# A change to a kernel

A Trainium2 kernel in raw Bass. Each change is traced through the code before it is run; then its result is given, and at the end why.

## The inputs

From the reference program:

~~~python
kernel_name = 'mk_gnn_resnorm_d4_gnn_r32_fb7b30'
~~~

The reference program's inputs, by name, type and shape:

~~~text
x: float32 [3125, 128]
src: int32 [103125]
dst: int32 [103125]
edge_attr_6: float32 [103125, 6]
edge_weight: float32 [103125]
L0_gnn_W1: float32 [128, 128]
L0_gnn_b1: float32 [128]
L0_gnn_W2: float32 [128, 128]
L0_gnn_b2: float32 [128]
L0_gnn_Wres: float32 [128, 128]
L0_gnn_bres: float32 [128]
L1_gnn_W1a: float32 [128, 128]
L1_gnn_b1a: float32 [128]
L1_gnn_W1b: float32 [128, 128]
L1_gnn_b1b: float32 [128]
L1_gnn_W2a: float32 [128, 128]
L1_gnn_b2a: float32 [128]
L1_gnn_W2b: float32 [128, 128]
L1_gnn_b2b: float32 [128]
L2_gnn_W: float32 [128, 128]
L2_gnn_bias: float32 [128]
L2_gnn_W_phi: float32 [128, 128]
L3_gnn_W: float32 [128, 128]
L3_gnn_b: float32 [128]
L3_gnn_We: float32 [6, 128]
L3_gnn_be: float32 [128]
~~~

## The kernel

This version passes the check below. Parts that the changes do not touch are left out, as marked.

~~~python
from contextlib import ExitStack
import concourse.bass as bass
from concourse import mybir
F32 = mybir.dt.float32
F16 = mybir.dt.float16
BF16 = mybir.dt.bfloat16
I32 = mybir.dt.int32
U32 = mybir.dt.uint32
ALU = mybir.AluOpType
ACT = mybir.ActivationFunctionType
AX = mybir.AxisListType.X
NODES = 3125
EDGES = 103125
D = 128
NP = 125
NC = NODES // NP
SLOTS = 64
PAIRS = (NC + 1) // 2
BT4 = 5
BLOCK = 256
WIN = BT4 * BLOCK
NBLK = BT4 * -(-(EDGES + SLOTS) // WIN)
FIND = 8
FINDS = -(-NC // FIND)
EP = NBLK * BLOCK
FE = 8
BATCH = 128 // FE
LO = NC + 1
UNITS = 15
SLOTS3 = 3
TPC = (NP + 1) // 2
UNITS_OF = (8, 7)
UNIT_AT = tuple(8 * u for u in range(UNITS_OF[0])) + tuple(TPC + 9 * u for u in range(UNITS_OF[1])) + (2 * TPC,)
STEP_AT = (0, 42, 84, 2 * TPC)
UNITS_TO = tuple(1 + max(u for u in range(UNITS) if UNIT_AT[u] < a) for a in STEP_AT[1:])
STEPS = len(STEP_AT) - 1
SUM_BANK = 7
LUMP_AT = (3, 5, 8, 10, 13)
LAST_BANK = 0
GRP = 4
GROUP_AT = (0, 4, 8, 12, 16, 20, 23, NC)
GROUPS = len(GROUP_AT) - 1
GCOL = GRP * NP
REC_AT = (0, 3, 6, 11, 16, 21, NC)
RECS = len(REC_AT) - 1
KCH = 5
W_KS = ((0, 12), (12, NC))
ROUNDS = 8
S8_REST = FE * (NC - BATCH)
EPS_LN = 1e-5
GAMMA = 0.1
EPS_STEP = 0.1
WEIGHT_MAX = 1000.0
X_MAX = 60.0
X_SCALE = 1024.0
L1_MAX = 1.0
TILES = EP // 128
ORDERED = -(-EDGES // 128)
ROUND_MAGIC = 1.5 * 2 ** 23
MID = NC // 2
def chunks_of(g):
    return GROUP_AT[g + 1] - GROUP_AT[g]
def groups_to(k):
    return sum(a < k for a in GROUP_AT[:-1])
def recs_to(k):
    return sum(a < k for a in REC_AT[:-1])
def layer_of(r):
    return [0, 1, 1, 2, 2, 2, 2, 3][r]
def build_program(nc, x, edge_pairs, edge_w, dst_blocks, edge_feats, w, out):
    ctx = ExitStack()
    with ctx:
        def sb(name, shape, dt=F32):
            return ctx.enter_context(nc.sbuf_tensor(name, shape, dt))
        def sem(name):
            return ctx.enter_context(nc.semaphore(name))
        count_mats = nc.dram_tensor("count_mats", (PAIRS, 2, 128, NC * NP), F16).ap()
        weight_mats = nc.dram_tensor("weight_mats", (PAIRS, 2, 128, NC * NP), F32).ap()
        inv_row = nc.dram_tensor("inv_row", (NC, NP), F32).ap()
        table = nc.dram_tensor("edge_table", (EP, 3), F32).ap()
        ps = ctx.enter_context(nc.psum_tensor("ps", [128, 8, 512], F32))
        ident = sb("ident", [128, 128])
        ident16 = sb("ident16", [128, 128], F16)
        x_buf = sb("x_buf", [128, PAIRS * 2 * NP])
        Xn = x_buf[0:NP, 0:NC * D].rearrange("p (c f) -> p c f", f=D)
        sum0 = x_buf[:, :]
        XT = sb("XT", [D, NODES])
        parts_even = sb("parts_even", [NP, 2, NC, D], F16)
        S8 = sb("S8", [NP, NC, FE])
        dinv = sb("dinv", [NP, NC])
# ... lines 90 to 99 left out
        WT = {k: sb("sbT_" + k, [D, D]) for k in ("L1_W1b", "L1_W2b", "L2_W", "L2_Wphi")}
        RAW = ("L1_W1a", "L1_W2a") + tuple(WT)
# ... lines 102 to 106 left out
        own_chunk = sb("own_chunk", [128, BATCH])
        bcol = sb("bcol", [D, 3])
        brow = sb("brow", [128, 5, D])
        stats = sb("stats", [NP, 2, GRP, 6])
# ... lines 111 to 121 left out
        ARENA = 155520
        arena = sb("arena", [128, ARENA // 4])
        def at(off, parts, shape, dt=F32):
            size = 4 if dt in (F32, I32, U32) else 2
            n = 1
            for s in shape:
                n *= s
            assert off % 4 == 0 and off + n * size <= ARENA, (off, shape)
            v = arena[0:parts, off // 4:off // 4 + -(-n * size // 4)]
            if dt != F32:
                v = v.bitcast(dt)[:, 0:n]
            names = "abcde"[:len(shape)]
            if len(shape) > 1:
                v = v.rearrange(f"p ({' '.join(names)}) -> p {' '.join(names)}",
                                **{names[i]: shape[i] for i in range(1, len(shape))})
            return v
        blk_first = at(82000, NBLK // BT4, [BT4], I32)
        blk_firstf = at(82032, NBLK // BT4, [BT4])
        blk_ones = at(82064, NBLK // BT4, [1], F16)
        node_no = at(75000, NBLK // BT4, [128], F16)
        before = at(17000, NBLK // BT4, [BT4, 128], F16)
        win_i = at(20000, 128, [WIN], I32)
        win = at(26000, 128, [WIN + FINDS * FIND])
        found = at(32000, 128, [FINDS, FIND], U32)
        t_rows = at(51200, 128, [TILES, 3])
        t_pairs = at(61056, 128, [TILES, 2], I32)
        t_w = at(36000, 128, [TILES])
        sdw = at(54000, 128, [NC, SLOTS, 3])
        w_slots = at(0, NP, [NC, SLOTS])
        rec = [at(o, NP, [2 * NC + 1, SLOTS], F16) for o in (6400, 12928, 40000, 46528)]
        hiR, loR, w1R, w2R = (r_[:, 1:, :].rearrange("p (c z) s -> p c z s", z=2)[:, :, 0, :] for r_ in rec)
        cntR = at(100000, NP, [NC, SLOTS])
        REC_MAX = max(z - a for a, z in zip(REC_AT, REC_AT[1:]))
        hi32 = [at(o, NP, [REC_MAX, SLOTS - 1]) for o in (106400, 112664)]
        lo32 = at(111400, NP, [REC_MAX, SLOTS - 1])
        raw_w = at(108280, D, [len(RAW), D])
        here = at(88000, 128, [ORDERED], I32)
        after = at(91232, 128, [ORDERED], I32)
        STG_C = NC * 2 * NP
        stg_all = at(0, 128, [2, STG_C // 2 + STG_C])
        stg_c = [at(37500 * i, 128, [2, NC, NP], F16) for i in range(2)]
        stg_w = [at(37500 * i + 12500, 128, [2, NC, NP]) for i in range(2)]
        STEP_MAX = max(z - a for a, z in zip(STEP_AT, STEP_AT[1:]))
        hot_hi = [at(o, 128, [STEP_MAX, 128], F16) for o in (75000, 85752, 142816)]
        hot_lo = [at(96504 + 6552 * i, 128, [3, STEP_MAX, LO], F16) for i in range(STEPS)]
        iota_hi = at(116200, 128, [128], F16)
        iota_lo = at(116456, 128, [LO], F16)
        code_base = at(116600, 128, [1])
        hi_c, hi_cf = (at(116608, 128, shape, F16) for shape in ([PAIRS, 2 * TPC, 2], [2 * PAIRS, TPC, 2]))
        lo_c, lo_cf = (at(123160, 128, shape, F16) for shape in ([PAIRS, 2 * TPC, 2], [2 * PAIRS, TPC, 2]))
        w_c, w_cf = (at(129712, 128, shape, F16) for shape in ([PAIRS, 2 * TPC, 2, 2], [2 * PAIRS, TPC, 2, 2]))
        attrs = [at(147328 + 2048 * i, 128, [SLOTS, FE]) for i in range(3)]
        slot_no = at(153600, NP, [SLOTS])
        slot_used = at(153856, NP, [SLOTS])
        l1_max = at(154112, 128, [6])
        RING = 4
        ring_c = [at(25000 * i, 128, [GRP, NC, NP], F16) for i in range(RING)]
        ring_w = [at(50000 * (i // 2) + (24000 if i % 2 else 0), 128, [GRP, W_KS[i % 2][1] - W_KS[i % 2][0], NP])
                  for i in range(RING)]
        T1 = [at(100000 + 2000 * i, D, [GCOL]) for i in range(2)]
        T2 = [at(104000 + 2000 * i, D, [GCOL]) for i in range(2)]
        Y = [at(108000 + 2048 * i, NP, [GRP, D]) for i in range(2)]
        Z = [at(112096 + 2048 * i, NP, [GRP, D]) for i in range(2)]
        parts_odd = at(116192, NP, [2, NC, D], F16)
        Cn = at(128992, NP, [NC, D])
        inv_deg = at(128992, D, [GROUPS, GRP * D])
        S8T = at(143328, 128, [2, NP])
# ... lines 189 to 200 left out
        h_dram = nc.dram_tensor("h_rows", (NODES, D), F32).ap()
        def parts(r):
            return parts_odd if r % 2 else parts_even
        def rows32(r):
            if r % 2:
                return at(116192, NP, [NC, D])
            return parts_even[:, :, :, :].rearrange("p a c f -> p (a c f)").bitcast(F32).rearrange("p (c f) -> p c f", f=D)
        def record_bank(b, n):
            return ps[:, b % 4, 0:n * TPC] if b < 12 else ps[:, 6, (b - 12) * TPC:(b - 12 + n) * TPC]
        consts = sem("consts")
        x_in = sem("x_in")
# ... lines 212 to 297 left out
        SUMS_PAD = 11
        OUT_PAD = 4
        MATS_PAD = 16
        NO_UNITS = UNITS_OF[0]
        def by_mode(eng, fast, general):
            eng.wait_ge(mode_ok, 1)
            m = eng.value_load(mode[0:1, 0:1], min_val=0, max_val=384)
            with eng.If(m == 0):
                fast()
            with eng.Else():
                general()
        block = ctx.enter_context(nc.Block())
        @block.sync
        def _(sp):
# ... lines 312 to 319 left out
            for i, t in enumerate((here, after)):
                sp.dma_start(t, flat[i:i + 128 * ORDERED].rearrange("(p t) -> p t", p=128)).then_inc(order_in, 16)
            rows = x.rearrange("(p c) f -> p c f", c=NC)
            for a, z in ((0, 112), (112, NP)):
                sp.dma_start(Xn[a:z, :, :], rows[a:z]).then_inc(x_in, 16)
            for i, k in enumerate(("L0_b1", "L1_b1a", "L1_b2a")):
                sp.dma_start(bcol[:, i:i + 1], w[k].rearrange("(d o) -> d o", o=1),
                             allow_slow_non_contiguous=True).then_inc(w_in, 16)
            sp.wait_ge(consts, 2)
# ... lines 329 to 331 left out
            def store_out(g):
                q = GROUPS * (ROUNDS - 1) + g
                sp.wait_ge(y_ready, g + 1)
                n = chunks_of(g)
                sp.dma_start(out.rearrange("(p c) f -> p c f", c=NC)[:, GROUP_AT[g]:GROUP_AT[g] + n, :],
                             Z[q % 2][:, 0:n, :]).then_inc(y_out[g % 2], 16)
            def stores():
                for g in range(GROUPS):
                    store_out(g)
                sp.wait_ge(y_out[0], 16 * ((GROUPS + 1) // 2))
                sp.wait_ge(y_out[1], 16 * (GROUPS // 2))
            def general():
                sp.wait_ge(col_ok, 16)
                sp.dma_start(g_pairs, edge_pairs.rearrange("(p t) c -> p t c", t=TILES)).then_inc(g_in, 16)
                sp.dma_start(g_feats, edge_feats.rearrange("(p t) c -> p t c", t=TILES)).then_inc(g_in, 16)
                stores()
            def fast_loads():
# ... lines 349 to 358 left out
                with sp.Fori(0, PAIRS // 2) as h:
                    for i, odd in enumerate((1, 0)):
                        for j, n in enumerate((UNITS_OF[0], UNITS)):
                            sp.wait_ge(weights_out, 2 * UNITS * h + UNITS * (i + 1) + n + OUT_PAD)
                            sp.dma_start(two_counts[bass.ds(h, 1), i, j].rearrange("a p n -> p (a n)"),
                                         stg_c[odd][:, j].rearrange("p k n -> p (k n)")).then_inc(mats_out[odd], 16)
                            sp.dma_start(two_weights[bass.ds(h, 1), i, j].rearrange("a p n -> p (a n)"),
                                         stg_w[odd][:, j].rearrange("p k n -> p (k n)")).then_inc(mats_out[odd], 16)
                def load(i):
                    r, g, m = items[i]
                    n, cs = chunks_of(g), slice(GROUP_AT[g] + 1, GROUP_AT[g + 1] + 1)
                    slot = (i + RING // 2) % RING
                    if layer_of(r) == 2:
                        a, z = (NP * k for k in W_KS[m])
                        sp.dma_start(ring_w[slot][:, 0:n, :, :].rearrange("p c k n -> p c (k n)"),
                                     weight_mats.rearrange("a j p n -> (a j) p n")[cs, :, a:z].rearrange("c p n -> p c n")).then_inc(slot_in[i % RING], 16)
                    else:
                        sp.dma_start(ring_c[slot][:, 0:n, :, :].rearrange("p c k n -> p c (k n)"),
                                     count_mats.rearrange("a j p n -> (a j) p n")[cs].rearrange("c p n -> p c n")).then_inc(slot_in[i % RING], 16)
# ... lines 378 to 387 left out
                sp.dma_start(inv_deg[:, 0:full, 0:GCOL],
                             row[:, 0:full * GCOL].rearrange("o (g n) -> o g n", n=GCOL).to_broadcast([D, full, GCOL])).then_inc(inv_in, 16)
                for g in range(full, GROUPS):
                    a, z = NP * GROUP_AT[g], NP * GROUP_AT[g + 1]
                    sp.dma_start(inv_deg[:, g, 0:z - a], row[:, a:z].to_broadcast([D, z - a])).then_inc(inv_in, 16)
                sp.wait_ge(mats_out[last % 2], 64 * (PAIRS // 2 + 1) + MATS_PAD)
                sp.wait_ge(sum0_out, PAIRS + 1)
# ... lines 395 to 400 left out
            by_mode(sp, fast_loads, general)
        @block.gpsimd
        def _(pool):
            nc.gpsimd.iota(node_no, [[NC, 128]], base=-(NODES // 2), channel_multiplier=0,
                           allow_small_or_imprecise_dtypes=True)
            nc.gpsimd.memset(blk_ones, 1.0).then_inc(node_no_ok, 1)
            nc.gpsimd.memset(ident[:, :], 0.0)
            nc.gpsimd.memset(eps_col[:, :], EPS_LN)
            nc.gpsimd.memset(one_col[:, :], 1.0)
            nc.gpsimd.iota(dval[:, :], [[1, FINDS * FIND]], base=0, channel_multiplier=NC,
                           allow_small_or_imprecise_dtypes=True)
            nc.gpsimd.iota(dmid[:, :], [[1, NC]], base=-MID, channel_multiplier=NC,
                           allow_small_or_imprecise_dtypes=True)
            nc.gpsimd.memset(magic_col[:, 0:1], ROUND_MAGIC)
            nc.gpsimd.memset(magic_col[:, 1:2], -ROUND_MAGIC)
            nc.gpsimd.iota(win[:, WIN:], [[1, FINDS * FIND]], base=0, channel_multiplier=NC,
                           allow_small_or_imprecise_dtypes=True)
            nc.gpsimd.iota(self_hi[:, :], [[0, NC]], base=0, channel_multiplier=1,
                           allow_small_or_imprecise_dtypes=True)
            nc.gpsimd.iota(self_lo[:, :], [[1, NC]], base=1, channel_multiplier=0,
                           allow_small_or_imprecise_dtypes=True)
            nc.gpsimd.memset(W8[:, :], 0.0).then_inc(consts, 1)
            pool.wait_ge(consts, 1)
            nc.gpsimd.affine_select(out=ident[:, :], in_=ident[:, :], compare_op=ALU.not_equal, fill=1.0,
                                    base=0, pattern=[[-1, 128]], channel_multiplier=1).then_inc(consts, 1)
            pool.wait_ge(blk_ok, 1)
            nc.gpsimd.indirect_dma_start(win_i, None, dst_blocks.rearrange("(a b) c -> a (b c)", b=BT4),
                                         bass.IndirectOffsetOnAxis(win_ati[:, :], 1)).then_inc(win_in, 16)
            table_v = table.rearrange("(a b) t -> a (b t)", b=SLOTS)
            pool.wait_ge(table_out, 16)
            for c in range(NC):
                if c % FIND == 0:
                    pool.wait_ge(ptr_ok, c // FIND + 1)
                nc.gpsimd.indirect_dma_start(sdw[:, c].rearrange("p s t -> p (s t)"), None, table_v,
                                             bass.IndirectOffsetOnAxis(ptr3[:, c:c + 1], 1)).then_inc(sd_in[recs_to(c + 1) - 1], 16)
            nc.gpsimd.iota(slot_no, [[1, SLOTS]], base=0, channel_multiplier=0,
                           allow_small_or_imprecise_dtypes=True)
            nc.gpsimd.iota(iota_hi, [[1, 128]], base=0, channel_multiplier=0,
                           allow_small_or_imprecise_dtypes=True)
            nc.gpsimd.iota(iota_lo, [[1, LO]], base=0, channel_multiplier=0,
                           allow_small_or_imprecise_dtypes=True).then_inc(iotas, 1)
            def general():
                pool.wait_ge(col_ok, 16)
                nc.gpsimd.iota(g_node, [[1, NC], [NC, NP]], base=0, channel_multiplier=0,
                               allow_small_or_imprecise_dtypes=True)
                nc.gpsimd.memset(g_zero, 0.0).then_inc(g_consts, 1)
                pool.wait_ge(g_in, 32)
                for r in range(ROUNDS):
                    if r:
                        pool.wait_ge(parts_ready, GROUPS * r)
                        pool.dma_start(h_dram.rearrange("(p c) f -> p c f", c=NC), g_rows).then_inc(g_stored, 16)
                        pool.wait_ge(g_stored, 16 * r)
                    with pool.Fori(0, TILES // 2) as i:
                        for j in range(2):
                            tile = TILES * r + 2 * i + j
                            pool.wait_ge(g_used, tile + TILES + 1)
                            nc.gpsimd.tensor_copy(g_idx[j], g_pairs[:, bass.ds(2 * i + j, 1), 0]).then_inc(g_idx_ok, 1)
                            pool.wait_ge(g_idx_ok, tile + 1)
                            pool.sem_inc(g_idx_seen, 1)
                            nc.gpsimd.indirect_dma_start(g_x[j], None, h_dram if r else x,
                                                         bass.IndirectOffsetOnAxis(g_idx[j], 0)).then_inc(g_x_in[j], 16)
            def fast():
                pool.wait_ge(rec_ok, RECS)
                nc.gpsimd.memset(stg_c[0][:, 0], 0.0).then_inc(blank_ok, 1)
                pool.wait_ge(sums_ok, UNITS * PAIRS + SUMS_PAD)
                feats_v = edge_feats.rearrange("(a b) t -> a (b t)", b=SLOTS)
                for c in range(NC):
                    if c >= 3:
                        pool.wait_ge(attrs_ok, c - 2)
                    nc.gpsimd.indirect_dma_start(attrs[c % 3].rearrange("p s t -> p (s t)"), None, feats_v,
                                                 bass.IndirectOffsetOnAxis(ptr8[:, c:c + 1], 1)).then_inc(attrs_in[c % 3], 16)
            by_mode(pool, fast, general)
        @block.vector
        def _(dve):
            v = nc.vector
            chain = [0]
            def link(ins):
                ins.then_inc(dve_chain, 1)
                chain[0] += 1
                dve.wait_ge(dve_chain, chain[0])
# ... lines 481 to 498 left out
            v.tensor_copy(eights[:, :].rearrange("p (c f) -> p c f", f=FE),
                          ident[0:FE, 0:FE].unsqueeze(1).to_broadcast([FE, BATCH, FE]))
            v.tensor_reduce(own_chunk[:, :], ident[:, :].rearrange("p (c f) -> p c f", f=FE), AX, ALU.add)
            v.memset(stats[:, :, :, :], 0.0)
# ... lines 503 to 527 left out
            def records(i):
# ... lines 529 to 532 left out
                cnt, wm = cntR[:, cs, :], w_slots[:, cs, :]
                link(v.tensor_tensor(cnt, sdw[0:NP, cs, :, 1], d_c[:, cs].to_broadcast([NP, n, SLOTS]), ALU.is_equal))
                v.tensor_tensor(wm, weight, cnt, ALU.mult)
                if i == RECS - 1:
# ... lines 537 to 556 left out
            for i, k in enumerate(("L1_W1a", "L1_W1b", "L1_W2a", "L1_W2b")):
                v.tensor_reduce(l1_max[:, i:i + 1], raw_w[:, RAW.index(k), :], AX, ALU.max, apply_absolute_value=True)
            v.tensor_reduce(l1_max[:, 4:5], bcol[:, 1:3], AX, ALU.max, apply_absolute_value=True)
            link(v.tensor_reduce(l1_max[0:1, 5:6], brow[0:1, 2, :], AX, ALU.max, apply_absolute_value=True))
            v.tensor_tensor(Wn["L0_Wres"][:, :], Wn["L0_Wres"][:, :], ident[:, :], ALU.add)
# ... lines 562 to 577 left out
            def degrees():
                link(v.tensor_scalar(inv_n[:, :], S8[:, :, 0], 1.0, None, ALU.max))
                link(v.reciprocal(inv_n[:, :], inv_n[:, :]))
                v.tensor_scalar(degr[:, :], S8[:, :, 1], 1.0, None, ALU.add).then_inc(deg_ok, 1)
            dve.wait_ge(flag_ps, 1)
            v.tensor_copy(mode[:, :], ps[0:1, SUM_BANK, 0:1]).then_inc(mode_ok, 1)
            degrees()
            def lower_x():
                v.scalar_tensor_tensor(parts_even[:, 1], Xn[:, :, :], X_SCALE, parts_even[:, 0], ALU.mult,
                                       ALU.subtract).then_inc(parts0_ok, 1)
            dve.wait_ge(round_ok, 1)
            lower_x()
            def produce(q, u, first=0):
                def code(cols, wide):
                    n = cols.shape[2]
                    return cols.rearrange("p q t j -> p (q t) j").unsqueeze(2).to_broadcast([128, n, wide // 2, 2])
                def numbers(row, n, wide):
                    return row.rearrange("p (a j) -> p a j", j=2).unsqueeze(1).to_broadcast([128, n, wide // 2, 2])
                t0, n = max(first, STEP_AT[u]), STEP_AT[u + 1] - max(first, STEP_AT[u])
                e = slice(t0 - STEP_AT[u], t0 - STEP_AT[u] + n)
                eq = hot_lo[u][:, 0, e, :]
                dve.wait_ge(sums_ok, UNITS * q + UNITS_TO[u] - UNITS + SUMS_PAD)
                v.tensor_tensor(eq.rearrange("p t (a j) -> p t a j", j=2), numbers(iota_lo, n, LO),
                                code(lo_c[:, bass.ds(q, 1), t0:t0 + n, :], LO), ALU.is_equal).then_inc(eq_ok, 1)
                v.tensor_tensor(hot_hi[u][:, e, :].rearrange("p t (a j) -> p t a j", j=2), numbers(iota_hi, n, 128),
                                code(hi_c[:, bass.ds(q, 1), t0:t0 + n, :], 128), ALU.is_equal)
                dve.wait_ge(eq_ok, STEPS * q + u + 1)
                both = w_c[:, bass.ds(q, 1), t0:t0 + n, :, :].rearrange("p q t k j -> p (q t k) j")
                v.tensor_tensor(hot_lo[u][:, 1:3, e, :].rearrange("p k t m -> p t k m"),
                                eq.unsqueeze(2).to_broadcast([128, n, 2, LO]),
                                both.unsqueeze(2).to_broadcast([128, 2 * n, LO // 2, 2]), ALU.mult).then_inc(hots_ok, 1)
            lns = [0]
            def layer_norm(dst, y, i, n):
                for c in range(n):
                    ins = v.bn_stats(stats[:, i, c, :], y[:, c, :])
                link(ins)
                for c in range(n):
                    ins = v.bn_aggr(mv[:, i, c, :], stats[:, i, c, :])
                ins.then_inc(var_ready, 1)
                lns[0] += 1
                dve.wait_ge(std_ready, lns[0])
                link(v.reciprocal(rstd[:, i, 0:n], std[:, i, 0:n]))
                for c in range(n):
                    ins = v.tensor_scalar(dst[:, c, :], y[:, c, :], mv[:, i, c, 0:1], rstd[:, i, c:c + 1],
                                          ALU.subtract, ALU.mult)
                return ins
            def split(r, g, n, src, general):
                if general:
                    if r and g == 0:
                        dve.wait_ge(g_stored, 16 * r)
                    v.tensor_copy(g_rows[:, GROUP_AT[g]:GROUP_AT[g] + n, :], src).then_inc(parts_ready, 1)
                    dve.wait_ge(parts_ready, GROUPS * r + g + 1)
                    return
                to = parts(r + 1)
                cs = slice(GROUP_AT[g], GROUP_AT[g] + n)
                link(v.tensor_copy(to[:, 0, cs, :], src))
                v.tensor_tensor(to[:, 1, cs, :], src, to[:, 0, cs, :], ALU.subtract).then_inc(parts_ready, 1)
            def scaled(r, g, n, src, z, scale, general):
                if general:
                    link(v.tensor_tensor(z, src, scale, ALU.mult))
                    split(r, g, n, z, True)
                else:
                    v.tensor_tensor(rows32(r + 1)[:, GROUP_AT[g]:GROUP_AT[g] + n, :], src, scale, ALU.mult).then_inc(parts_ready, 1)
            def first_sum(q, general):
                r, g = divmod(q, GROUPS)
                n = chunks_of(g) * NP
                if r == 0 and not general:
                    dve.sem_inc(t1_ready, 1)
                    return
                t1 = T1[q % 2][:, 0:n]
                xt = XT[:, NP * GROUP_AT[g]:NP * GROUP_AT[g] + n]
# ... lines 649 to 675 left out
            def finish(q, general):
# ... lines 677 to 681 left out
                pc = ps[0:NP, 4 + i, :].rearrange("p (c f) -> p c f", f=D)[:, 0:n, :]
                scale = dinv[:, cs].unsqueeze(2).to_broadcast([NP, n, D])
                def bias(k):
                    return brow[0:NP, k:k + 1, :].to_broadcast([NP, n, D])
                dve.wait_ge(s2_done, q + 1)
                if r == 0:
# ... lines 688 to 732 left out
            def moments_0(g):
# ... lines 734 to 736 left out
                dve.wait_ge(s2_done, g + 1)
                v.tensor_tensor(y, pc, brow[0:NP, 0:1, :].to_broadcast([NP, n, D]), ALU.add).then_inc(s2_read, 1)
                dve.wait_ge(s2_read, g + 1)
                for c in range(n):
# ... lines 741 to 746 left out
            def scales_0(g):
                i, n = g % 2, chunks_of(g)
                dve.wait_ge(std_ready, g + 1)
                link(v.reciprocal(rstd[:, i, 0:n], std[:, i, 0:n]))
                v.scalar_tensor_tensor(shift[:, i, 0:n], mv[:, i, 0:n, 0], -1.0, rstd[:, i, 0:n],
                                       ALU.mult, ALU.mult).then_inc(scale_ready, 1)
            def rest_0(g):
                cs = slice(GROUP_AT[g], GROUP_AT[g + 1])
                dve.wait_ge(v_ready, g + 1)
                link(v.tensor_copy(parts(1)[:, 0, cs, :], Xn[:, cs, :]))
                v.tensor_tensor(parts(1)[:, 1, cs, :], Xn[:, cs, :], parts(1)[:, 0, cs, :], ALU.subtract).then_inc(parts_ready, 1)
                dve.sem_inc(t1_ready, 1)
            def attributes(c):
                buf = attrs[c % 3][0:NP]
                link(v.tensor_scalar(slot_used, slot_no, S8[:, c, 0:1], None, ALU.is_lt))
                dve.wait_ge(attrs_in[c % 3], 16 * (c // 3 + 1))
                link(v.tensor_tensor(buf, buf, slot_used.unsqueeze(2).to_broadcast([NP, SLOTS, FE]), ALU.mult))
                v.tensor_reduce(S8[:, c, 2:FE], buf[:, :, 2:FE].rearrange("p s f -> p f s"), AX, ALU.add).then_inc(attrs_ok, 1)
            def spread_w8():
                v.tensor_tensor(W8_by_chunk, W8_rep[:, :].unsqueeze(1).to_broadcast([128, BATCH, D]),
                                own_chunk[:, :].unsqueeze(2).to_broadcast([128, BATCH, D]), ALU.mult).then_inc(w8_ok, 1)
            def fast():
                dve.wait_ge(iotas, 1)
                dve.wait_ge(col_ok, 4)
                dve.sem_inc(eq_ok, 1)
                dve.sem_inc(hots_ok, 1)
                for u in range(1, STEPS):
                    produce(0, u, TPC)
                dve.wait_ge(col_ok, 16)
                with dve.Fori(1, PAIRS) as q:
                    for u in range(STEPS):
                        produce(q, u)
                dve.wait_ge(sq_ok, 1)
                link(v.reciprocal(dinv[:, :], degr[:, :]))
                dve.wait_ge(xt0_ok, GROUPS)
                for g in range(GROUPS):
                    moments_0(g)
                    if g:
                        rest_0(g - 1)
                    scales_0(g)
                rest_0(GROUPS - 1)
                for q in range(GROUPS, ROUNDS * GROUPS):
                    first_sum(q, False)
                    finish(q, False)
                    if layer_of(q // GROUPS) == 2 and q - 3 * GROUPS < NC:
                        attributes(q - 3 * GROUPS)
                        if q - 3 * GROUPS == NC - 1:
                            dve.wait_ge(attrs_ok, NC)
                            spread_w8()
            def general():
# ... lines 797 to 800 left out
                def one_hots(a, m):
                    with dve.Fori(0, TILES // 2) as i:
                        for j in range(2):
                            tile = bass.ds(2 * i + j, 1)
                            dve.wait_ge(g_used, TILES * a + 2 * i + j + 1)
                            if a == 0:
                                v.tensor_copy(g_f8[j], g_feats[:, tile, :].rearrange("p a f -> p (a f)"))
                            v.tensor_scalar(g_hot[j], g_node, g_dst[:, tile], g_feats[:, tile, m],
                                            ALU.is_equal, ALU.mult).then_inc(g_hot_ok, 1)
                def take(a, n_part):
                    dve.wait_ge(g_used, TILES * (a + 1) + 2)
                    for g in range(GROUPS):
                        n = chunks_of(g) * NP
                        ins = v.tensor_copy(g_sum[0:n_part, NP * GROUP_AT[g]:NP * GROUP_AT[g] + n], ps[0:n_part, g, 0:n])
                    ins.then_inc(g_taken, 1)
                    dve.wait_ge(g_taken, a + 1)
# ... lines 817 to 833 left out
            def count_again(path):
                def run():
                    at_branch = chain[0], lns[0]
                    path()
                    chain[0], lns[0] = at_branch
                return run
            by_mode(dve, count_again(fast), count_again(general))
        @block.scalar
        def _(act):
# ... lines 843 to 848 left out
            for i, k in enumerate(("L0_b2", "L0_bres", "L1_b1b", "L1_b2b", "L2_bias")):
                act.dma_start(brow[:, i, :], w[k].rearrange("(o d) -> o d", o=1).to_broadcast([128, D])).then_inc(w_in, 16)
            def record_hi(i):
                cs, n = slice(REC_AT[i], REC_AT[i + 1]), REC_AT[i + 1] - REC_AT[i]
                whole = hi32[i % 2][:, 0:n, :]
                act.wait_ge(sd_in[i], 16 * n)
                s.activation(whole, sdw[0:NP, cs, 0:SLOTS - 1, 0], ACT.Identity, bias=magic_col[0:NP, 0:1],
                             scale=1.0 / NC).then_inc(rec_hi_chain, 1)
                act.wait_ge(rec_hi_chain, i + 1)
                s.activation(hiR[:, cs, 0:SLOTS - 1], whole, ACT.Identity, bias=magic_col[0:NP, 1:2]).then_inc(rec_hi_ok, 1)
# ... lines 859 to 867 left out
            def record_columns(b):
                g, k = divmod(b, 4)
                n = min(8, NC - 8 * g)
                act.wait_ge(col_ps, b + 1 if g < 3 else 16)
                src = record_bank(b, n).rearrange("p (c t) -> p c t", t=TPC).unsqueeze(3).to_broadcast([128, n, TPC, 2])
                cs = slice(8 * g + 1, 8 * g + 1 + n)
                if k == 1:
                    ins = s.activation(lo_cf[:, cs, :, :], src, ACT.Identity, bias=code_base, scale=1.0)
                else:
                    to = hi_cf[:, cs, :, :] if k == 0 else w_cf[:, cs, :, k - 2, :]
                    ins = s.activation(to, src, ACT.Copy)
                ins.then_inc(col_ok, 1)
            record_hi(3)
# ... lines 881 to 893 left out
            for b in range(8, 16):
                record_columns(b)
            def roots():
                act.wait_ge(deg_ok, 1)
                s.activation(degr[:, :], degr[:, :], ACT.Sqrt).then_inc(sq_ok, 1)
            def relu_bias(q):
                r, g = divmod(q, GROUPS)
                n = chunks_of(g) * NP
                act.wait_ge(s1_done, q + 1)
                if q >= 2:
                    act.wait_ge(s2_done, q - 1)
                s.activation(T2[q % 2][:, 0:n], ps[:, 2 + q % 2, 0:n], ACT.Relu,
                             bias=bcol[:, 0:1]).then_inc(t2_ready, 1)
            def columns(q):
                r, g = divmod(q, GROUPS)
                n = chunks_of(g) * NP
                act.wait_ge(s3_done, q + 1)
                s.activation(XT[:, NP * GROUP_AT[g]:NP * GROUP_AT[g] + n], ps[:, 6 + q % 2, 0:n], ACT.Copy).then_inc(xt_ready, 1)
            def fast():
                def sums_of(u, weight):
                    bank, n = 2 * (u % SLOTS3), UNIT_AT[u + 1] - UNIT_AT[u]
                    src = ps[:, bank:bank + 2, 0:2 * LO * n].rearrange("p b (t m) -> p m b t", m=2 * LO)
                    return src[:, LO * weight:LO * weight + NC]
                def leave(q, odd, u):
                    j = int(u >= UNITS_OF[0])
                    a, z = UNIT_AT[u] - TPC * j, UNIT_AT[u + 1] - TPC * j
                    by = int(z == TPC)
                    def halves(stg):
                        return stg[odd][:, j, :, by:by + NP - 1].rearrange("p k (h t) -> p k h t", h=2)[:, :, :, a - by:z - by]
                    act.wait_ge(sums_ok, UNITS * q + u + 1 + SUMS_PAD)
                    s.activation(halves(stg_c), sums_of(u, 0), ACT.Copy).then_inc(counts_out, 1)
                    s.activation(halves(stg_w), sums_of(u, 1), ACT.Copy).then_inc(weights_out, 1)
                def sum_out(q):
                    act.wait_ge(agg0_done, q + 3)
                    s.activation(sum0[:, bass.ds(q * (2 * NP), 2 * NP)], ps[:, SUM_BANK, 0:2 * NP], ACT.Copy,
                                 scale=1.0 / X_SCALE).then_inc(sum0_out, 1)
                def pair(q, odd, first=False):
                    if first:
                        act.wait_ge(mats_out[odd], MATS_PAD)
                    else:
                        act.wait_ge(mats_out[odd], 32 * q + (-16 if odd else MATS_PAD))
                    act.wait_ge(agg0_done, q + 1)
                    for u in range(NO_UNITS if first else 0, UNITS):
                        leave(q, odd, u)
                        if u == LUMP_AT[-1] and not first:
                            sum_out(q - 1)
                act.sem_inc(sum0_out, 1)
                pair(0, 0, first=True)
                roots()
                with act.Fori(1, PAIRS, 2) as q:
                    pair(q, 1)
                    pair(q + 1, 0)
                after_build(False)
            def general():
                roots()
                act.wait_ge(deg_ok, 2)
                s.activation(degr[:, :], degr[:, :], ACT.Sqrt).then_inc(sq_ok, 1)
                after_build(True)
            def after_build(general):
                def take_degrees(g):
                    n = chunks_of(g) * NP
                    act.wait_ge(rep_ps, g + 1)
                    s.activation(inv_deg[:, g, 0:n], ps[:, g % 2, 0:n], ACT.Copy).then_inc(rep_ok, 1)
# ... lines 957 to 1003 left out
        def _(pe):
# ... lines 1005 to 1026 left out
                    for j in range(2):
                        a = 2 * c + 1 - j
                        ins = t.matmul(record_bank(b, n)[:, i * TPC:i * TPC + TPC],
                                       rec[k][:, a:a + 2, :].rearrange("p c s -> p (c s)"),
                                       ident16[0:NP, (TPC - 1) * j:(TPC - 1) * j + TPC], start=(j == 0), stop=(j == 1))
                ins.then_inc(col_ps, 1)
            pe.wait_ge(ident_ok, 1)
            for b in range(4):
                record_rows(b)
            pe.wait_ge(w_in, 16 * 21)
            for i, k in enumerate(WT):
                t.transpose(ps[:, 4, i * D:i * D + D], raw_w[:, RAW.index(k), :], ident[:, :]).then_inc(wt_ps, 1)
            pe.wait_ge(w8_in, 1)
            pe.wait_ge(xt0_ok, GROUPS)
            t.matmul(ps[:, SUM_BANK, 0:D], eights[:, :], W8[:, :], start=True, stop=True).then_inc(w8_ps, 1)
            for b in range(4, 8):
                record_rows(b)
            pe.wait_ge(wt_copied, 3)
            for i in range(2):
                wb = WT[("L1_W1b", "L1_W2b")[i]]
                t.matmul(ps[:, 5, i * D:i * D + D], raw_w[:, i, :], wb[:, :], start=True, stop=True)
                ins = t.matmul(ps[0:NP, 5, 2 * D + i * D:3 * D + i * D], bcol[:, 1 + i:2 + i].to_broadcast([D, NP]),
                               wb[:, :], start=True, stop=True)
            ins.then_inc(fold_ps, 1)
            pe.wait_ge(flag_ok, 1)
            pe.wait_ge(w8_ok, 1)
            t.matmul(ps[0:1, SUM_BANK, 0:1], flags[:, 0:1], one_col[:, :], start=True, stop=True).then_inc(flag_ps, 1)
            for b in range(8, 16):
                record_rows(b)
            def product1(q, general=False):
                r, g = divmod(q, GROUPS)
                n = chunks_of(g)
                bank = 2 + q % 2
                if r == 0:
                    if q >= 2:
                        pe.wait_ge(t2_ready, q - 1)
                    if general:
                        pe.wait_ge(t1_ready, q + 1)
                    elif g == GROUPS - 1:
                        pe.wait_ge(sum0_out, PAIRS + 1)
                    rhs = T1[q % 2][:, 0:n * NP] if general else sum0[:, NP * (GROUP_AT[g] + 1):NP * (GROUP_AT[g] + 1 + n)]
                    t.matmul(ps[:, bank, 0:n * NP], Wn["L0_W1"][:, :], rhs, start=True, stop=True).then_inc(s1_done, 1)
                    return
                if layer_of(r) == 1:
                    return
                if q - 2 < 3 * GROUPS:
                    pe.wait_ge(t2_ready, GROUPS)
                elif q - 2 < 7 * GROUPS:
                    pe.wait_ge(s2_read, q - 1)
                if layer_of(r) == 2:
                    pe.wait_ge(t1_ready, q + 1)
                    for c in range(n):
                        ins = t.matmul(ps[0:NP, bank, c * D:c * D + D], T1[q % 2][:, c * NP:c * NP + NP],
                                       WT["L2_Wphi"][:, :], start=True, stop=True)
                    ins.then_inc(s1_done, 1)
                elif g == 0:
                    if not general:
                        pe.wait_ge(attrs_ok, NC)
                    flat = S8[:, :, :].rearrange("p c f -> p (c f)")
                    t.transpose(ps[:, bank, 0:NP], flat[:, 0:128], ident[0:NP, 0:NP])
                    t.transpose(ps[0:S8_REST, bank, NP:2 * NP], flat[:, 128:128 + S8_REST],
                                ident[0:NP, 0:NP]).then_inc(s8_ps, 1)
            def product2(q):
# ... lines 1090 to 1097 left out
                if r == 7:
                    pe.wait_ge(s8_ok, 1)
                    pe.wait_ge(w8_ok, 2)
                    for lo, hi, m in ((0, min(n, max(0, BATCH - GROUP_AT[g])), 0), (min(n, max(0, BATCH - GROUP_AT[g])), n, 1)):
                        if hi > lo:
                            rows, k = (128, GROUP_AT[g] + lo) if m == 0 else (S8_REST, GROUP_AT[g] + lo - BATCH)
                            t.matmul(ps[0:NP, 4 + q % 2, lo * D:hi * D], S8T[0:rows, m, :],
                                     W8_by_chunk[0:rows, k:k + hi - lo, :].rearrange("p c f -> p (c f)"),
                                     start=True, stop=False, skip_group_check=True)
                if layer_of(r) == 2:
# ... lines 1108 to 1124 left out
            def transposes(q):
                r, g = divmod(q, GROUPS)
                pe.wait_ge(v_ready, q + 1)
                if q >= 2:
                    pe.wait_ge(xt_ready, q - 1)
                for c in range(chunks_of(g)):
                    k = GROUP_AT[g] + c
                    src = Y[q % 2][:, c, :] if r == 1 else Cn[:, k, :] if 3 <= r < 6 else Xn[:, k, :]
                    ins = t.transpose(ps[:, 6 + q % 2, c * NP:c * NP + NP], src, ident[0:NP, 0:NP])
                ins.then_inc(s3_done, 1)
            def need_parts(r, g, k_end):
                if g == 0:
                    if r == 0:
                        pe.wait_ge(parts0_ok, 1)
                    else:
                        pe.wait_ge(parts_ready, GROUPS * (r - 1) + groups_to(k_end))
            def aggregate(q):
# ... lines 1142 to 1146 left out
                def count_steps(slot, k0, loop):
                    for kk in range(KCH):
                        k = k0 + kk
                        for j in range(2):
                            ks = bass.ds(k, 1) if loop else slice(k, k + 1)
                            rhs = slot[:, 0:chunks_of(g), ks, :].rearrange("p c a n -> p c (a n)")
                            lhs = xs[:, j, ks, :].rearrange("p a f -> p (a f)")
                            ins = t.matmul(o, lhs, rhs, start=(not loop and k == 0 and j == 0),
                                           stop=(not loop and k == NC - 1 and j == 1))
                    return ins
                def weight_steps(slot, m, ks):
                    for k in ks:
                        rhs = slot[:, 0:chunks_of(g), k - W_KS[m][0], :]
                        ins = t.matmul(o, xs[:, k, :], rhs, start=(k == 0), stop=(k == NC - 1))
                    return ins
                def earlier_1():
                    if q >= 1:
                        product1(q - 1)
                    if q == GROUPS:
                        transposes(q - 3)
                    if q >= 2 and (q - 2) // GROUPS < 7:
                        transposes(q - 2)
                def earlier_2():
                    if q >= 1:
                        product2(q - 1)
# ... lines 1172 to 1206 left out
            def spread_degrees(g):
                if g >= 2:
                    pe.wait_ge(rep_ok, g - 1)
                for c in range(chunks_of(g)):
                    k = GROUP_AT[g] + c
                    ins = t.matmul(ps[:, g % 2, c * NP:c * NP + NP], inv_n[:, k:k + 1].to_broadcast([NP, 128]),
                                   ident[0:NP, 0:NP], start=True, stop=True)
                ins.then_inc(rep_ps, 1)
            def fast():
# ... lines 1216 to 1221 left out
                def sum_counts(q, counts, ks):
                    o = ps[:, SUM_BANK, 0:2 * NP]
                    for k in ks:
                        if k == 0:
                            pe.wait_ge(sum0_out, q + 1)
                        for j in range(2):
                            ins = t.matmul(o, parts_even[:, j, k, :], counts[:, :, k, :],
                                           start=(k == 0 and j == 0), stop=(k == NC - 1 and j == 1),
                                           skip_group_check=True)
                        if k == NC - 1:
                            ins.then_inc(agg0_done, 1)
                def chunk(q, odd):
                    counts = (stg_all[0:NP, bass.ds((q + 1) % 2, 1), 0:STG_C // 2].bitcast(F16)
                              .rearrange("p a (j k t) -> p (a j) k t", j=2, k=NC))
                    for u in range(UNITS_OF[0], UNITS) if odd else range(0, UNITS_OF[0]):
                        if u == LUMP_AT[0]:
                            pe.wait_ge(counts_out, UNITS * q)
                        if u in LUMP_AT:
                            k0 = KCH * LUMP_AT.index(u)
                            sum_counts(q - 1, counts, range(k0, k0 + KCH))
                        pe.wait_ge(weights_out, UNITS * q + u - SLOTS3 + 1 + OUT_PAD)
                        bank = 2 * (u % SLOTS3)
                        for T in range(UNIT_AT[u], UNIT_AT[u + 1]):
                            step = sum(T >= a for a in STEP_AT) - 1
                            if T == STEP_AT[step] or T == TPC:
                                pe.wait_ge(hots_ok, STEPS * q + step + 1)
                            o, e = 2 * LO * (T - UNIT_AT[u]), T - STEP_AT[step]
                            for a, z in ((0, 2), (2, 3)):
                                for j in range(2):
                                    rows = slice(SLOTS * j, SLOTS * j + SLOTS)
                                    ins = t.matmul(ps[:, bank + j, o + (LO if a else 0):o + 2 * LO], hot_hi[step][rows, e, :],
                                                   hot_lo[step][rows, a:z, e, :],
                                                   start=(T == UNIT_AT[u] and not a), stop=False, skip_group_check=True)
                        ins.then_inc(sums_ok, 1)
                pe.wait_ge(parts0_ok, 1)
                pe.wait_ge(blank_ok, 1)
                with pe.Fori(0, PAIRS) as q:
                    chunk(q, 1)
                    with pe.If(q < PAIRS - 1):
                        chunk(q + 1, 0)
                def sum_last(ks):
                    counts = stg_c[(PAIRS - 1) % 2][0:NP]
                    for k in ks:
                        for j in range(2):
                            ins = t.matmul(ps[:, LAST_BANK, 0:2 * NP], parts_even[:, j, k, :], counts[:, :, k, :],
                                           start=(k == 0 and j == 0), stop=(k == NC - 1 and j == 1),
                                           skip_group_check=True)
                    if NC - 1 in ks:
                        ins.then_inc(agg0_done, 1)
                pe.wait_ge(counts_out, UNITS * PAIRS)
                pe.wait_ge(weights_out, UNITS * PAIRS + OUT_PAD)
                pe.wait_ge(sum0_out, PAIRS)
# ... lines 1274 to 1336 left out
_WEIGHTS = {
# ... lines 1338 to 1344 left out
def kernel(**inputs):
# ... lines 1346 to 1348 left out
    pad = EP - EDGES
    src, dst = np.asarray(inputs["src"]), np.asarray(inputs["dst"])
    src = np.concatenate([src, np.zeros(pad, src.dtype)])
    dst = np.concatenate([dst, np.full(pad, NODES, dst.dtype)])
    attr, weight = np.asarray(inputs["edge_attr_6"]), np.asarray(inputs["edge_weight"])
    feats = np.concatenate([np.ones((EDGES, 1), weight.dtype), weight[:, None], attr], axis=1)
    feats = np.concatenate([feats, np.zeros((pad, FE), weight.dtype)])
    arrays = {
        "x": np.ascontiguousarray(inputs["x"]),
        "edge_pairs": np.ascontiguousarray(np.stack([src, dst], axis=1)),
        "edge_w": np.ascontiguousarray(feats[:, 1]),
        "dst_blocks": np.ascontiguousarray(dst.reshape(NBLK, BLOCK)),
# ... lines 1361 to 1364 left out
    aps = {k: nc.dram_tensor("in_" + k, a.shape, mybir.dt.from_np(a.dtype), kind="ExternalInput").ap()
           for k, a in arrays.items()}
    out = nc.dram_tensor("out", (NODES, D), F32, kind="ExternalOutput").ap()
    build_program(nc, aps["x"], aps["edge_pairs"], aps["edge_w"], aps["dst_blocks"], aps["edge_feats"],
                  {k: aps[k] for k in _WEIGHTS}, out)
    r = run_bass_kernel_spmd(nc, [{"in_" + k: a for k, a in arrays.items()}], core_ids=[0])
    return r.results[0]["out"]
~~~

## The check

Each version is built for the chip and then run in the instruction-level simulator with its race detector on. The run must end, and the outputs must be finite and agree with the reference within bounds. A version can fail by a data race, a semaphore race, a deadlock, NaN or inf, wrong values, a read of memory that it has not written, or a refusal by the build. The simulator fills memory that was never written with NaN and refuses most reads of bytes that still belong to an earlier tile.

## Change 1, to the kernel above

~~~diff
--- before.py
+++ after.py
@@ -26,6 +26,7 @@
 FE = 8
 BATCH = 128 // FE
 LO = NC + 1
+HI = NP + 1
 UNITS = 15
 SLOTS3 = 3
 TPC = (NP + 1) // 2
@@ -162,9 +163,9 @@
         stg_c = [at(37500 * i, 128, [2, NC, NP], F16) for i in range(2)]
         stg_w = [at(37500 * i + 12500, 128, [2, NC, NP]) for i in range(2)]
         STEP_MAX = max(z - a for a, z in zip(STEP_AT, STEP_AT[1:]))
-        hot_hi = [at(o, 128, [STEP_MAX, 128], F16) for o in (75000, 85752, 142816)]
+        hot_hi = [at(o, 128, [STEP_MAX, HI], F16) for o in (75000, 85752, 142816)]
         hot_lo = [at(96504 + 6552 * i, 128, [3, STEP_MAX, LO], F16) for i in range(STEPS)]
-        iota_hi = at(116200, 128, [128], F16)
+        iota_hi = at(116200, 128, [HI], F16)
         iota_lo = at(116456, 128, [LO], F16)
         code_base = at(116600, 128, [1])
         hi_c, hi_cf = (at(116608, 128, shape, F16) for shape in ([PAIRS, 2 * TPC, 2], [2 * PAIRS, TPC, 2]))
@@ -435,7 +436,7 @@
                                              bass.IndirectOffsetOnAxis(ptr3[:, c:c + 1], 1)).then_inc(sd_in[recs_to(c + 1) - 1], 16)
             nc.gpsimd.iota(slot_no, [[1, SLOTS]], base=0, channel_multiplier=0,
                            allow_small_or_imprecise_dtypes=True)
-            nc.gpsimd.iota(iota_hi, [[1, 128]], base=0, channel_multiplier=0,
+            nc.gpsimd.iota(iota_hi, [[1, HI]], base=0, channel_multiplier=0,
                            allow_small_or_imprecise_dtypes=True)
             nc.gpsimd.iota(iota_lo, [[1, LO]], base=0, channel_multiplier=0,
                            allow_small_or_imprecise_dtypes=True).then_inc(iotas, 1)
@@ -599,8 +600,8 @@
                 dve.wait_ge(sums_ok, UNITS * q + UNITS_TO[u] - UNITS + SUMS_PAD)
                 v.tensor_tensor(eq.rearrange("p t (a j) -> p t a j", j=2), numbers(iota_lo, n, LO),
                                 code(lo_c[:, bass.ds(q, 1), t0:t0 + n, :], LO), ALU.is_equal).then_inc(eq_ok, 1)
-                v.tensor_tensor(hot_hi[u][:, e, :].rearrange("p t (a j) -> p t a j", j=2), numbers(iota_hi, n, 128),
-                                code(hi_c[:, bass.ds(q, 1), t0:t0 + n, :], 128), ALU.is_equal)
+                v.tensor_tensor(hot_hi[u][:, e, :].rearrange("p t (a j) -> p t a j", j=2), numbers(iota_hi, n, HI),
+                                code(hi_c[:, bass.ds(q, 1), t0:t0 + n, :], HI), ALU.is_equal)
                 dve.wait_ge(eq_ok, STEPS * q + u + 1)
                 both = w_c[:, bass.ds(q, 1), t0:t0 + n, :, :].rearrange("p q t k j -> p (q t k) j")
                 v.tensor_tensor(hot_lo[u][:, 1:3, e, :].rearrange("p k t m -> p t k m"),
@@ -912,14 +913,14 @@
             def fast():
                 def sums_of(u, weight):
                     bank, n = 2 * (u % SLOTS3), UNIT_AT[u + 1] - UNIT_AT[u]
-                    src = ps[:, bank:bank + 2, 0:2 * LO * n].rearrange("p b (t m) -> p m b t", m=2 * LO)
+                    src = ps[0:HI, bank:bank + 2, 0:2 * LO * n].rearrange("p b (t m) -> p m b t", m=2 * LO)
                     return src[:, LO * weight:LO * weight + NC]
                 def leave(q, odd, u):
                     j = int(u >= UNITS_OF[0])
                     a, z = UNIT_AT[u] - TPC * j, UNIT_AT[u + 1] - TPC * j
                     by = int(z == TPC)
                     def halves(stg):
-                        return stg[odd][:, j, :, by:by + NP - 1].rearrange("p k (h t) -> p k h t", h=2)[:, :, :, a - by:z - by]
+                        return stg[odd][0:HI, j, :, by:by + NP - 1].rearrange("p k (h t) -> p k h t", h=2)[:, :, :, a - by:z - by]
                     act.wait_ge(sums_ok, UNITS * q + u + 1 + SUMS_PAD)
                     s.activation(halves(stg_c), sums_of(u, 0), ACT.Copy).then_inc(counts_out, 1)
                     s.activation(halves(stg_w), sums_of(u, 1), ACT.Copy).then_inc(weights_out, 1)
@@ -1249,7 +1250,7 @@
                             for a, z in ((0, 2), (2, 3)):
                                 for j in range(2):
                                     rows = slice(SLOTS * j, SLOTS * j + SLOTS)
-                                    ins = t.matmul(ps[:, bank + j, o + (LO if a else 0):o + 2 * LO], hot_hi[step][rows, e, :],
+                                    ins = t.matmul(ps[0:HI, bank + j, o + (LO if a else 0):o + 2 * LO], hot_hi[step][rows, e, :],
                                                    hot_lo[step][rows, a:z, e, :],
                                                    start=(T == UNIT_AT[u] and not a), stop=False, skip_group_check=True)
                         ins.then_inc(sums_ok, 1)
~~~

### Trace

1. The hunks, in order.
   - H1 adds `HI = NP + 1`, which is 126.
   - H2 narrows `hot_hi` from [42, 128] to [42, 126] F16 and `iota_hi` from 128 to 126 columns. Offsets stay.
   - H3 makes the iota count HI.
   - H4 makes the VectorE `is_equal` in `produce` HI wide.
   - H5 makes `sums_of` read `ps[0:HI, ...]` in banks 0 to 5, and makes `halves` write `stg[odd][0:HI, j, ...]`, for both `stg_c` and `stg_w`.
   - H6 makes the one-hot matmul write `ps[0:HI, bank + j, ...]`.
   - No semaphore, wait or loop bound is altered.

2. Sizes (H1, H2). `STEP_AT` is (0, 42, 84, 126), so `STEP_MAX` is 42. One `hot_hi` holds 42·126·2 = 10584 bytes.
   - The first ends at 85584, below 85752. The second ends at 96336, below 96504, where `hot_lo` starts. The third ends at 153400, below `slot_no` at 153600.
   - `iota_hi` is 252 bytes at 116200, ending at 116452, below 116456.
   - 10584 and 252 are both multiples of 4, so the bitcast slice in `at` is exact.

3. The iota and the comparison (H3, H4). Is every column of `hot_hi` that is read also written? `numbers(iota_hi, n, HI)` views 126 columns as 63 pairs, and `code(..., HI)` broadcasts `wide // 2` = 63. The output `(a j)` with j=2 is also 63 by 2. The iota writes all 126 values before `.then_inc(iotas, 1)` on the last iota of the three, and `dve.wait_ge(iotas, 1)` stays. Rows are 252 bytes, still 4-byte steps. The code counts source blocks of NC nodes, 125 of them, so columns 0 to 124 hold everything needed and column 125 is spare. A code outside 0 to 125 simply matches no column.

4. First and last trips of `produce`. Trip q=0 runs u=1 and u=2 with `first` = 63: u=1 gives t0 = 63, n = 21, e = 21..42; u=2 gives t0 = 84, n = 42. Trip q=12 has n = 42 for all three steps. The matmul in `chunk(q, 1)` reads T from 63 to 125 for q=0, inside what was written, and `hots_ok` guards each step as before.

5. The matmul (H6). `hot_hi[step][rows, e, :]` now has 126 stationary columns, and the output is 126 partitions from partition 0. Are these legal and equal in count? Both are 126. The moving operand and the contraction of 64 rows are unchanged. `start` on the first tile of a unit clears the bits over the bank on all four quadrants, since the Trainium skill's PSUM page rounds the written partitions up to whole 32-partition quadrants. 126 rounds to 128, the same zero region. Later tiles use disjoint columns whose bits are clear, so they overwrite, and the `2:3` part accumulates nowhere, being at offset `LO`.
   - Correction: with `a == 0` the moving part has 2·LO columns from `o`, and with `a == 2` it has LO columns from `o + LO`. The second does add to the first on those columns, because their bits were just set. This is the high-plus-low weight sum and it is unaffected by the row count.

6. The evacuation (H5). `sums_of` and `halves` both have 126 partitions, so the shapes agree. The rows read are exactly the rows written by the matmul. The columns: for u=7, a = 56, z = 63, `by` = 1, giving columns 56..62 and 118..124; earlier units fill 0..55 and 62..117. All 125 columns are filled in partitions 0..125. Partitions 126 and 127 of `stg_c` and `stg_w` lose their only printed writer in the build loop, apart from `memset(stg_c[0][:, 0], 0.0)`.

7. Who reads partitions 126 and 127? The PE consumers: `counts` in `chunk` takes `stg_all[0:NP, ...]`, and `sum_last` takes `stg_c[...][0:NP]`. Those stop at 124. The stores on SP do not: `stg_c[odd][:, j].rearrange("p k n -> p (k n)")` and `stg_w[odd][:, j].rearrange(...)` take all 128 partitions, matching the 128 rows of `count_mats` and `weight_mats`. They were not narrowed.

8. Were those bytes written by anything earlier? Question: does an older arena tenant cover them in partitions 126 and 127?
   - `stg_c[1]` spans 37500..50000. Of the 128-partition views, `t_w` covers 36000..39240 (`NBLK` = 405, `TILES` = 810). `rec` at 40000 and 46528 has NP = 125 partitions. Thus 39240..50000 has no printed tenant there.
   - `stg_w[0]` spans 12500..37500. `before` at 17000 has 81 partitions, `rec` at 6400 and 12928 has 125, and `win_i` starts at 20000. Thus 12500..20000 in partitions 126 and 127 has none either.
   - `stg_w[1]` spans 50000..75000, with `t_rows` from 51200, so 50000..51200 is bare. `ring_c` and `ring_w` cover these ranges, but their loads come after the stores.
   - The views in left-out lines 189 to 200 and the left-out parts of `fast_loads` are not seen. The before version filled all 128 rows by ScalarE and, apart from the `memset` of `stg_c[0][:, 0]`, printed no other fill.

9. The first trip of the store loop: h=0, i=0, odd=1, j=0. SP waits `weights_out` ≥ 0 + 15 + 8 + 4 = 27. The preset of this semaphore is in a left-out line. After the wait it reads `stg_c[1][:, 0]`, bytes 37500..43750, in partitions 0..127. Bytes 39240..43750 of partitions 126 and 127 were never written, so the DMA reads the NaN fill. The next DMA reads `stg_w[1][:, 0]` from 50000, bare up to 51200 in those rows. A middle trip, h=3, meets the same bytes, still unwritten. The pair-0 stores in left-out lines may meet them earlier.

10. Does the bad data reach the result? `weight_steps` and `count_steps` multiply `slot` by `xs`, whose rows come from `parts(r)` or `rows32`, 125 partitions, so a matching `slot` must be cut to 125. That cut is in left-out lines of `aggregate`. Finite outputs are therefore likely; the trouble is the read itself, not the numbers.

11. Ordering. Narrower writes keep the same `counts_out`, `weights_out` and `mats_out` sequence, so every old pair of accesses stays ordered. Older tenants in rows 126 and 127 such as `sdw` and `t_rows` are waited for through `sd_in` and `table_out` before the records exist, well before a store.

12. Weighing. Space, shapes, accumulation and ordering close. One fault remains and is certain on every schedule: the 128-partition stores read rows 126 and 127 that nothing printed writes any more. The check lists a read of unwritten memory as a failure. The doubt is whether a plain DMA copy of such bytes, whose contents no matmul consumes, is refused; if tolerated, the version would pass. The forecast is a failure by the unwritten read, met at an early matrix store.

Verdict before the run: it reads memory that it has not written, or goes out of bounds (chance of passing: 30 in 100).

### Result

The version read memory that it had not written, or went out of bounds.

~~~text
RuntimeError: Attempt to read data for sbuf tensor arena (id: 51) accessed memory that's partially uninitialized
~~~

## Trying a fix

Steps 7 to 9 found this: the tensor `arena` in the message holds `stg_c` and `stg_w`, whose rows 126 and 127 the stores still read. The store that fails first is not named. A repair needs one row count, HI, for staging, DRAM matrices and rings, likely reaching left-out stores too.

~~~diff
--- before.py
+++ after.py
@@ -75,6 +75,6 @@
         def sem(name):
             return ctx.enter_context(nc.semaphore(name))
-        count_mats = nc.dram_tensor("count_mats", (PAIRS, 2, 128, NC * NP), F16).ap()
-        weight_mats = nc.dram_tensor("weight_mats", (PAIRS, 2, 128, NC * NP), F32).ap()
+        count_mats = nc.dram_tensor("count_mats", (PAIRS, 2, HI, NC * NP), F16).ap()
+        weight_mats = nc.dram_tensor("weight_mats", (PAIRS, 2, HI, NC * NP), F32).ap()
         inv_row = nc.dram_tensor("inv_row", (NC, NP), F32).ap()
         table = nc.dram_tensor("edge_table", (EP, 3), F32).ap()
@@ -161,6 +161,6 @@
         STG_C = NC * 2 * NP
         stg_all = at(0, 128, [2, STG_C // 2 + STG_C])
-        stg_c = [at(37500 * i, 128, [2, NC, NP], F16) for i in range(2)]
-        stg_w = [at(37500 * i + 12500, 128, [2, NC, NP]) for i in range(2)]
+        stg_c = [at(37500 * i, HI, [2, NC, NP], F16) for i in range(2)]
+        stg_w = [at(37500 * i + 12500, HI, [2, NC, NP]) for i in range(2)]
         STEP_MAX = max(z - a for a, z in zip(STEP_AT, STEP_AT[1:]))
         hot_hi = [at(o, 128, [STEP_MAX, HI], F16) for o in (75000, 85752, 142816)]
@@ -177,6 +177,6 @@
         l1_max = at(154112, 128, [6])
         RING = 4
-        ring_c = [at(25000 * i, 128, [GRP, NC, NP], F16) for i in range(RING)]
-        ring_w = [at(50000 * (i // 2) + (24000 if i % 2 else 0), 128, [GRP, W_KS[i % 2][1] - W_KS[i % 2][0], NP])
+        ring_c = [at(25000 * i, HI, [GRP, NC, NP], F16) for i in range(RING)]
+        ring_w = [at(50000 * (i // 2) + (24000 if i % 2 else 0), HI, [GRP, W_KS[i % 2][1] - W_KS[i % 2][0], NP])
                   for i in range(RING)]
         T1 = [at(100000 + 2000 * i, D, [GCOL]) for i in range(2)]
~~~

Stores that slice the staging views with `:` now read exactly the 126 rows that ScalarE fills, and loads fetch only stored rows into rings of equal height. Offsets, sizes per partition, waits and semaphore counts stay. The risk is a left-out line that names 128 rows or builds its own view of the matrices, which would give a shape mismatch or another unwritten read. Printed stores and loads all use open slices, so a pass is likely. Chance of passing: 82 in 100.

The patched version passed the check.

The pass confirms that unfilled rows were the fault. The patch cures it and keeps the whole change: waits and counts stand, and the stores send 126 rows. That the views reach left-out stores was a guess, which the pass supports but does not show. No hunk was tested alone, and the patched version was not run on a chip. Filling the two spare rows once, after the last use of the older tenants there and before the stores, would be another repair (not run).

## Why change 1 failed

The rule is the check's own: a DMA that copies bytes never written is refused, even where no product uses them. Before the change the printed writers of the staging, ScalarE and the `memset` of `stg_c[0][:, 0]`, covered all 128 partitions, so each printed store found its rows written.

A chip would likely be unharmed: `parts_even`, `parts_odd` and `rows32` have 125 partitions, so no contraction should use rows 126 and 127. The slot cut in `aggregate` is unprinted (not run).

The trace in hindsight. The forecast was right, and by the real cause. Steps 7 to 9 decided it and hold. Recounted: `TILES` 810, `t_w` end 39240, first wait 27, `hot_hi` ends 85584, 96336 and 153400. Step 5 corrected its own remark about the `2:3` part. The doubt in step 12, whether a plain DMA of bytes no matmul consumes is refused, is settled: it is. Step 10 rested on left-out lines of `aggregate`, and the pair-0 remark in step 9 on left-out lines of `fast_loads`; the message does not tell which store failed first. The patched version passed with the narrow evacuation kept.

To carry over. When a producer's partition count is narrowed, list every reader of the buffer, DMA stores included, and check the dropped rows for an earlier writer; where there is none, either narrow the readers, here through the buffer's views and the DRAM tensors they are stored to, or fill the dropped rows before the first read.
